# A change to a kernel

A Trainium2 kernel in raw Bass. Each change is traced through the code before it is run; then its result is given, and at the end why.

## The inputs

From the reference program:

~~~python
kernel_name = 'mk_cond_seq_d2_seqx_r2_d04e05'
~~~

The reference program's inputs, by name, type and shape:

~~~text
x: float32 [2, 2048, 512]
itok_B_34_63: int32 [2]
fside_Bx16xSxS_0: float32 [2, 16, 2048, 2048]
condB_theta: float32 [2]
condB_phi: float32 [2]
mask_Bx1xSxS_bk0: bool [2, 1, 2048, 2048]
L0_cond_W_ada: float32 [512, 1024]
L0_cond_b_ada: float32 [1024]
L0_cond_Wq: float32 [512, 512]
L0_cond_bq: float32 [512]
L0_cond_Wk: float32 [512, 512]
L0_cond_bk: float32 [512]
L0_cond_Wv: float32 [512, 512]
L0_cond_bv: float32 [512]
L0_cond_Wo: float32 [512, 512]
L0_cond_bo: float32 [512]
L0_cond_W1: float32 [512, 2048]
L0_cond_b1: float32 [2048]
L0_cond_W2: float32 [2048, 512]
L0_cond_b2: float32 [512]
L0_cond_g2: float32 [512]
L0_cond_beta2: float32 [512]
~~~

## The kernel

This version passes the check below. Parts that the changes do not touch are left out, as marked.

~~~python
import math
from contextlib import ExitStack
import numpy as np
import concourse.bass as bass
from concourse import mybir
F32 = mybir.dt.float32
F32R = mybir.dt.float32r
BF16 = mybir.dt.bfloat16
U8 = mybir.dt.uint8
I32 = mybir.dt.int32
ALU = mybir.AluOpType
ACT = mybir.ActivationFunctionType
AXIS_X = mybir.AxisListType.X
P = 128
B, S, D, F = 2, 2048, 512, 2048
H = 16
DH = D // H
DB = D // P
FB = F // P
TOK = 512
QT = TOK // P
NS = S // TOK
NU = B * NS
KB = S // P
EPS = 1e-5
MASKED = -3.0e38
R = 2 * QT
TRIPS = B * S // (R * P) * H
QSCALE = 1.0 / math.sqrt(DH)
NUM_STEPS, RESCALE = 100.0, 4000.0
# ... lines 31 to 33 left out
ROUNDER = 1.5 * 2.0**23
SIN_MAX = 3.1415925
def chain(eng, sem, base):
    count = [0]
    def link(ins):
        count[0] += 1
        ins.then_inc(sem, 1)
        eng.wait_ge(sem, base + count[0])
    link.count = count
    return link
class Streams:
    EARLY = 2
    def __init__(self, nc, sem, ctx):
        with ExitStack() as rounded:
            self.keys = rounded.enter_context(nc.sbuf_tensor("keys", [P, 2, S], F32R))
            self.queries = rounded.enter_context(nc.sbuf_tensor("queries", [P, 2, TOK], F32R))
        self.keys_again = ctx.enter_context(nc.sbuf_tensor("keys_again", [P, 2, S], F32))
        self.queries_again = ctx.enter_context(nc.sbuf_tensor("queries_again", [P, 2, TOK], F32))
        self.ring = ctx.enter_context(nc.sbuf_tensor("ring", [P, R, S], F32))
        self.penb = ctx.enter_context(nc.sbuf_tensor("penb", [P, R, S], BF16))
# ... lines 54 to 56 left out
        self.q_in = [sem(f"q_in{i}") for i in range(2)]
        self.masked = sem("masked")
class Stored:
    def __init__(self, groups, values, xm, pen, per_tile):
        self.groups, self.values, self.xm, self.pen, self.per_tile = groups, values, xm, pen, per_tile
    def all_groups(self, eng):
        for s in self.groups:
            eng.wait_ge(s, 16 + NU * self.per_tile)
        eng.wait_ge(self.values, 16 + NU * 16)
    def first_values(self, eng):
        eng.wait_ge(self.values, 16 + NS * 16)
def of_head(rows, b, h):
    group, member = b * DB + h // 4, h % 4
    return rows[bass.ds(group, 1)].rearrange("o (r m) n -> (o m) r n", m=4)[bass.ds(member, 1)].rearrange("o r n -> (o r) n")
PE_MASKED = 192
POOL_MASKED = S - PE_MASKED
def phase_a(nc, sem, streams, side, x, timestep, mask, theta, phi, W_ada, b_ada, Wq, bq, Wk, bk, Wv, bv, freqs,
            q_rows, k_rows, v_heads, xm_scratch, pen_scratch, ident, trig):
    with ExitStack() as ctx:
        def sb(name, shape, dt=F32):
            return ctx.enter_context(nc.sbuf_tensor(name, shape, dt))
# ... lines 78 to 112 left out
        bankT = [ctx.enter_context(nc.psum_tensor(f"a_T{i}", [P, TOK], F32)) for i in range(4)]
        bankG = [ctx.enter_context(nc.psum_tensor(f"a_G{i}", [P, TOK], F32)) for i in range(4)]
# ... lines 115 to 147 left out
        NG = 3 * DB
        STORES = 2 * 64
        PREFETCHED = Streams.EARLY + 2
        TURN_AFTER = 8
        LN_LINKS, PART_LINKS = 4, 2 * DB
        def by_dim(columns):
            return columns.rearrange("p (h d) -> p d h", d=DH)
        def first_tile(u):
            return isinstance(u, int) and u == 0
        def last_tile(u):
            return isinstance(u, int) and u == NU - 1
        block = ctx.enter_context(nc.Block())
        @block.gpsimd
        def _(pool):
            nc.gpsimd.memset(ident[:], 0.0).then_inc(const_ready, 1)
            pool.wait_ge(const_ready, 1)
            nc.gpsimd.affine_select(out=ident[:], in_=ident[:], compare_op=ALU.not_equal, fill=1.0,
                                    base=0, pattern=[[-1, P]], channel_multiplier=1).then_inc(const_ready, 1)
            pool.wait_ge(streams.bias_in[0], 16)
            pool.wait_ge(streams.pen_in[0], 16)
            ring, penb = streams.ring, streams.penb
            nc.gpsimd.tensor_tensor(ring[:, 0, 0:POOL_MASKED], ring[:, 0, 0:POOL_MASKED], penb[:, 0, 0:POOL_MASKED], ALU.add).then_inc(streams.masked, 1)
        @block.sync
        def _(sp):
            def row(v, n):
                return v.rearrange("(o n) -> o n", o=1).to_broadcast([P, n])
# ... lines 174 to 188 left out
            def store_xm(v):
                sp.wait_ge(xm_ready, v + 1)
                sp.dma_start(xm_scratch[bass.ds(v, 1)].rearrange("u p n -> (u p) n"),
                             xm.rearrange("p t n -> p (t n)")).then_inc(xm_stored, 16)
            def attention_tile(j):
                sp.dma_start(streams.ring[:, j, :], side[0, j * P:(j + 1) * P, :]).then_inc(streams.bias_in[j], 16)
                sp.dma_start(streams.penb[:, j, :], pen_scratch[0, :, j * S:(j + 1) * S]).then_inc(streams.pen_in[j], 16)
            def attention_head():
                sp.wait_ge(stored[0], 16 + NS * STORES)
                sp.wait_ge(pen_stored, 16 + 16)
                sp.dma_start(streams.keys[:, 0, :].bitcast(F32), of_head(k_rows, 0, 0)).then_inc(streams.k_in, 16)
                sp.dma_start(streams.queries[:, 0, :].bitcast(F32), of_head(q_rows, 0, 0)[:, 0:TOK]).then_inc(streams.q_in[0], 16)
            def store_pen(u):
                sp.wait_ge(pen_ready, u * QT + QT)
                sp.dma_start(pen_scratch[bass.ds(u, 1)].rearrange("u p n -> (u p) n"),
                             pen.rearrange("p t n -> p (t n)")).then_inc(pen_stored, 16)
            def tile(u):
                b, s = u // NS, u % NS
                for g in range(2 * DB):
# ... lines 208 to 215 left out
                    i = g % 4
                    to = k_rows if g < DB else q_rows
                    parts = (part_hi, part_lo, part_lo, part_hi) if g < DB else (part_hi, part_lo, part_hi, part_lo)
                    for n, part in enumerate(parts):
                        sp.dma_start(to[bass.ds(b * DB + i, 1), n * P:(n + 1) * P, bass.ds(s * TOK, TOK)].rearrange("o r n -> (o r) n"),
                                     part[:, i, :].bitcast(F32)).then_inc(stored[i], 16)
                if not last_tile(u):
# ... lines 223 to 233 left out
        def _(act):
            def load_x(u):
                act.dma_start(xin, x[bass.ds(u, 1)].rearrange("u (t p) n -> p (u t) n", p=P)).then_inc(x_in, 16)
            def load_mask(u):
                act.dma_start(mask_in, mask[bass.ds(u, 1)].rearrange("u (t p) n -> p (u t) n", p=P)).then_inc(mask_ld, 16)
            def permute(w, loaded):
                nc.scalar.copy(w[:].rearrange("p c (i d h) -> p (c i) d h", d=DH, h=4),
                               loaded.rearrange("p c (i h d) -> p (c i) d h", d=DH, h=4)).then_inc(by_dim_ready, 1)
            def spread(v):
                act.wait_ge(var_ready, v + 1)
                nc.scalar.activation(std[:], mean_var[:, :, 1], ACT.Sqrt, bias=eps_a[:]).then_inc(std_ready, 1)
            def store_values(u):
                b, s = u // NS, u % NS
                act.wait_ge(proj_used, u * NG + NG + 4)
                act.dma_start(v_heads[bass.ds(b * H, H), :, bass.ds(s * QT * DH, QT * DH)].rearrange("h p n -> p h n"),
                              v_out.rearrange("p h t d -> p h (t d)")).then_inc(v_stored, 16)
            def copy_turned(v):
                for c in range(DB):
                    act.wait_ge(xt_psum, v * DB + c + 1 + 4)
                    if not first_tile(v):
                        if c < DB - 1:
                            act.wait_ge(xt_free, (v - 1) * (DB - 1) + c + 1)
                        else:
                            act.wait_ge(proj_ready, v * NG)
                    nc.scalar.copy(xT[:, c, :], bankT[c][:]).then_inc(xt_ready, 1)
            def penalty(u, t):
                if t == 0:
                    act.wait_ge(mask_ld, u * 16 + 16)
                    act.wait_ge(pen_stored, u * 16 + 16)
                nc.scalar.activation(pen[:, t, :], mask_in[:, t, :], ACT.Copy, scale=MASKED).then_inc(pen_ready, 1)
# ... lines 264 to 300 left out
        def _(dve):
# ... lines 302 to 327 left out
            def ln_link(ins, v, n):
                ins.then_inc(ln_chain, 1)
                dve.wait_ge(ln_chain, v * LN_LINKS + n)
# ... lines 331 to 361 left out
            def of_batch(rows, v):
                if isinstance(v, int):
                    return rows[:, v // NS, :]
                return rows[:, bass.ds(v // NS, 1), :].rearrange("p o n -> p (o n)")
            def modulation(b):
                dve.wait_ge(ada_ready, 2 * b + (1 if b == 0 else 2))
                nc.vector.scalar_tensor_tensor(out=scale1[:, b, :], in0=bankG[2 * b][:], scalar=1.0,
                                               in1=b_ada_all[:, 0:D], op0=ALU.add, op1=ALU.add).then_inc(ada_used, 1)
                dve.wait_ge(ada_ready, 2 * b + (2 if b == 0 else 3))
                nc.vector.tensor_tensor(shift[:, b, :], bankG[2 * b + 1][:], b_ada_all[:, D:2 * D], ALU.add).then_inc(ada_used, 1)
# ... lines 372 to 409 left out
            def modulation(b):
                for half_ in range(2):
                    for c in range(DB):
                        last = nc.tensor.matmul(bankG[2 * b + half_][:], emb_wide[:, 2 * c + b, :],
                                                w_ada[:, c, half_ * D:(half_ + 1) * D], start=(c == 0), stop=(c == DB - 1))
                    last.then_inc(ada_ready, 1)
            def turn(v):
                pe.wait_ge(xm_ready, v + 1)
                for c in range(DB):
                    for t in range(QT):
                        last = nc.tensor.transpose(bankT[c][:, t * P:(t + 1) * P], xm[:, t, c * P:(c + 1) * P], ident[:])
                    last.then_inc(xt_psum, 1)
# ... lines 422 to 457 left out
class Programs:
    def __init__(self, sync, gpsimd, scalar, vector, tensor, left=None):
        self.sync, self.gpsimd, self.scalar, self.vector, self.tensor = sync, gpsimd, scalar, vector, tensor
        self.left = left
class Left:
    def __init__(self, ring, penb, probT, keys, queries, values, scores, bankT, bank_ctx,
                 masked, scored, added, exp_done, turned, pv_done, ctx_copied, ctx_stored, SCORED0, TURNED0, PV0):
        self.ring, self.penb, self.probT = ring, penb, probT
        self.keys, self.queries, self.values = keys, queries, values
        self.scores, self.bankT, self.bank_ctx = scores, bankT, bank_ctx
        self.masked, self.scored, self.added, self.exp_done, self.turned = masked, scored, added, exp_done, turned
        self.pv_done, self.ctx_copied, self.ctx_stored = pv_done, ctx_copied, ctx_stored
        self.SCORED0, self.TURNED0, self.PV0 = SCORED0, TURNED0, PV0
def phase_b(nc, sem, ctx, streams, stored, PREFETCHED, side, q_rows, k_rows, v_heads, pen_scratch, ctx_scratch, ident, sums_all, low_all):
    CH = 2
    CW = S // CH
    N = 512
    QR = KB // 4
    GROUPS = B * S // (R * P)
    NT = TRIPS * R
    UNITS = TRIPS * 2
    assert QR * P == N
    def sb(name, shape, dt=F32):
        return ctx.enter_context(nc.sbuf_tensor(name, shape, dt))
    ring, penb = streams.ring, streams.penb
    keys, queries = streams.keys, streams.queries
    values = sb("values", [P, 2, KB, DH])
    low_part = sb("low_part", [P, R])
    low = sb("low", [P, R])
# ... lines 487 to 489 left out
    scores = [ctx.enter_context(nc.psum_tensor(f"scores{i}", [P, CW], F32)) for i in range(CH)]
    bankT = [ctx.enter_context(nc.psum_tensor(f"b_T{i}", [P, N], F32)) for i in range(3)]
    bank_ctx = ctx.enter_context(nc.psum_tensor("bank_ctx", [P, TOK], F32))
    bias_in, pen_in, k_in, q_in, masked = streams.bias_in, streams.pen_in, streams.k_in, streams.q_in, streams.masked
    v_in = [sem(f"v_in{i}") for i in range(2)]
    identb_ready = sem("identb_ready")
    scored = sem("scored")
    added = sem("added")
    low_kept = sem("low_kept")
    exp_done = sem("exp_done")
    turned = sem("turned")
    out_act = sem("out_act")
    out_dve = sem("out_dve")
    pv_done = sem("pv_done")
    ctx_copied = sem("ctx_copied")
    ctx_stored = sem("ctx_stored")
    SCORED0, TURNED0, PV0 = 2 * R * CH, 4 * R, 2
    def turn_bank(t, n):
        return bankT[(0, 1, 2, 0)[n] if t % 2 == 0 else (2, 1, 0, 2)[n]]
    def sync(sp):
        def load_head(b, pair, h, first):
            it = (b * (GROUPS // B) + pair) * H + h
            for j in range(R):
                i, hh, qt = it * R + j, j // QT, j % QT
                if known(it) and j < PREFETCHED:
                    continue
                if known(it):
                    after_first_stage(sp, j)
                else:
                    sp.wait_ge(turned, i * 4 + 4)
                sp.dma_start(ring[:, j, :], side[bass.ds(b * H + h, 1), bass.ds((pair * R + j) * P, P), :].rearrange("o q k -> (o q) k")).then_inc(bias_in[j], 16)
                if first:
                    sp.dma_start(penb[:, j, :], pen_scratch[bass.ds(b * NS + pair * 2 + hh, 1), :, qt * S:(qt + 1) * S].rearrange("o p n -> (o p) n")).then_inc(pen_in[j], 16)
                if j == 0:
                    sp.wait_ge(scored, it * R * CH + R * CH)
                    sp.dma_start(keys[:, bass.ds(it % 2, 1), :].rearrange("p o n -> p (o n)").bitcast(F32),
                                 of_head(k_rows, b, h)).then_inc(k_in, 16)
                if qt == 0:
                    sp.wait_ge(scored, it * R * CH + (R + QT * (1 + hh)) * CH)
                    sp.dma_start(queries[:, hh, :].bitcast(F32),
                                 of_head(q_rows, b, h)[:, bass.ds((pair * 2 + hh) * TOK, TOK)]).then_inc(q_in[hh], 16)
        def after_first_stage(sp, j):
            if j == PREFETCHED:
                sp.wait_ge(stored.pen, 16 + NU * 16)
                sp.wait_ge(stored.xm, NU * 16)
            if j == R - 1:
                stored.all_groups(sp)
        def load_group(b, pair):
            load_head(b, pair, 0, True)
            with sp.Fori(1, H) as h:
                load_head(b, pair, h, False)
        load_group(0, 0)
        with sp.Fori(1, GROUPS) as g:
            load_group(g // (GROUPS // B), g % (GROUPS // B))
    def gpsimd(pool):
        def mask(g, h, j):
            pool.wait_ge(bias_in[j], (g * H + h) * 16 + 16)
            pool.wait_ge(pen_in[j], g * 16 + 16)
            nc.gpsimd.tensor_tensor(ring[:, j, 0:POOL_MASKED], ring[:, j, 0:POOL_MASKED], penb[:, j, 0:POOL_MASKED], ALU.add).then_inc(masked, 1)
        for j in range(1, R):
            mask(0, 0, j)
        with pool.Fori(1, H) as h:
            for j in range(R):
                mask(0, h, j)
        with pool.Fori(1, GROUPS) as g:
            with pool.Fori(0, H) as h:
                for j in range(R):
                    mask(g, h, j)
    def known(v):
        return isinstance(v, int)
    def live(number, count):
        return not known(number) or 0 <= number < count
    def need(eng, s, v):
        if not known(v) or v > 0:
            eng.wait_ge(s, v)
    def trips(eng, step, after):
        for j in range(R):
            step(0, j)
        with eng.Fori(1, TRIPS) as it:
            for j in range(R):
                step(it, j)
        after(-1)
        for j in range(R):
            step(TRIPS, j)
            after(j)
    def closing(it, j):
        return it * 2 - 2 if j < QT else it * 2 - 1
    def column(all_tiles, it, j):
        if known(it):
            return all_tiles[:, it, j:j + 1]
        return all_tiles[:, bass.ds(it, 1), j:j + 1].rearrange("p o n -> p (o n)")
    def vector(dve, after):
        nc.vector.tensor_copy(identb[:], ident[:]).then_inc(identb_ready, 1)
        def copy_quarter(it, j, n, lag):
            t, k = it * R + j - lag, (j - lag) % R
            hh, q = k // QT, k % QT
            if known(t) and t == 0 and n == 2:
                stored.all_groups(dve)
            if live(t, NT):
                dve.wait_ge(turned, TURNED0 + t * 4 + n + 1)
                if q == 0 and n == 2:
                    dve.wait_ge(pv_done, PV0 - 1 + (it * 2 if j == 2 else it * 2 + 1))
                nc.vector.tensor_copy(probT[:, hh, QR * n:QR * (n + 1), q * P:(q + 1) * P],
                                      turn_bank(k, n)[:].rearrange("p (c q) -> p c q", c=QR)).then_inc(out_dve, 1)
        def add(it, j, c):
            i = it * R + j
            if live(i, NT):
                dve.wait_ge(scored, SCORED0 + i * CH + c + 1)
                if c == 0:
                    dve.wait_ge(masked, i + 1)
                else:
                    dve.wait_ge(added, i * CH + c)
                    if j == 0:
                        need(dve, low_kept, it)
# ... lines 604 to 609 left out
        def step(it, j):
            add(it, j, 0)
            copy_quarter(it, j, 3, 3)
            add(it, j, 1)
            copy_quarter(it, j, 2, 2)
        trips(dve, step, after)
    def scalar(act, after):
        def load_values(it, hh):
            batch, h = it // (TRIPS // B), it % H
            act.dma_start(values[:, hh, :, :].rearrange("p k d -> p (k d)"),
                          v_heads[bass.ds(batch * H + h, 1)].rearrange("o p n -> (o p) n")).then_inc(v_in[hh], 16)
        act.sem_inc(ctx_stored, 16)
        stored.first_values(act)
        load_values(0, 0)
        load_values(0, 1)
        def step(it, j):
            i = it * R + j
            if live(i - 1, NT):
                k, trip = (j - 1) % R, it if j else it - 1
                act.wait_ge(added, i * CH)
                if j == 0:
                    nc.scalar.copy(low_all[:, bass.ds(trip, 1), :].rearrange("p o n -> p (o n)"), low[:]).then_inc(low_kept, 1)
                nc.scalar.activation(ring[:, k, :], ring[:, k, :], ACT.Exp, bias=low[:, k:k + 1], scale=-1.0,
                                     accum_out=column(sums_all, trip, k)).then_inc(exp_done, 1)
            if live(i - 2, NT):
# ... lines 635 to 638 left out
                for n in (0, 1):
                    act.wait_ge(turned, TURNED0 + (i - 2) * 4 + n + 1)
                    if q == 0 and n == 0:
                        act.wait_ge(pv_done, PV0 - 1 + (it * 2 if j == 2 else it * 2 + 1))
# ... lines 643 to 645 left out
            if j % QT == 1 and live(unit, UNITS):
                act.wait_ge(pv_done, PV0 + unit + 1)
                act.wait_ge(ctx_stored, unit * 16 + 16)
                nc.scalar.copy(ctxp[:], bank_ctx[:]).then_inc(ctx_copied, 1)
                if not known(it) or it < TRIPS:
                    load_values(it, hh)
            if j % QT == 2 and live(unit, UNITS):
                trip = it - 1
                act.wait_ge(ctx_copied, unit + 1)
                act.dma_start(ctx_scratch[bass.ds((trip // H) * 2 * H + hh * H + trip % H, 1)].rearrange("o p n -> (o p) n"),
                              ctxp[:]).then_inc(ctx_stored, 16)
        trips(act, step, after)
    def tensor(pe, after):
        pe.sem_inc(scored, SCORED0)
        pe.sem_inc(turned, TURNED0)
        pe.sem_inc(pv_done, PV0)
        pe.wait_ge(identb_ready, 1)
        def score(it, j, c):
            i, hh, q = it * R + j, j // QT, j % QT
            if live(i, NT):
                if j == 0 and c == 0:
                    pe.wait_ge(k_in, it * 16 + 16)
                if q == 0 and c == 0:
                    pe.wait_ge(q_in[hh], it * 16 + 16)
                need(pe, added, i * CH + c - 1)
            for n in range(CW // N):
                if n == CW // N - 1:
                    free_before_turn(it, j, c)
                if live(i, NT):
                    last = nc.tensor.matmul(scores[c][:, n * N:(n + 1) * N], queries[:, hh, q * P:(q + 1) * P],
                                            keys[:, bass.ds(it % 2, 1), c * CW + n * N:c * CW + (n + 1) * N].rearrange("p o n -> p (o n)"),
                                            start=True, stop=not (c == CH - 1 and n == CW // N - 1))
            if live(i, NT):
                if c == CH - 1:
                    pe.wait_ge(pen_in[j], (it // H) * 16 + 16)
                    last = nc.tensor.matmul(scores[c][:, CW - PE_MASKED:CW], identb[:], penb[:, j, POOL_MASKED:S],
                                            start=False, stop=True)
                last.then_inc(scored, 1)
        def free_before_turn(it, j, c):
            t = it * R + j - 2
            if live(t, NT):
                if c == 0:
                    pe.wait_ge(exp_done, t + 1)
                else:
                    need(pe, out_dve, t * 2 - 1)
        def turn(it, j, n):
# ... lines 692 to 705 left out
            if live(t, NT):
                last.then_inc(turned, 1)
        def weighed(it, j):
            unit = it * 2 - 2 if j < 2 else it * 2 - 1 if j < 6 else it * 2
            return (j - 2) % QT, unit, 1 if 2 <= j < 6 else 0
        def copied_before_weigh(it, j):
            n, unit, hh = weighed(it, j)
            if live(unit, UNITS):
                pe.wait_ge(out_act if n < 2 else out_dve, (unit * QT + QT - 1) * 2 + n % 2 + 1)
        def weigh(it, j):
            n, unit, hh = weighed(it, j)
            if live(unit, UNITS) and n == 0:
                pe.wait_ge(v_in[hh], it * 16 if j == 2 else it * 16 + 16)
                need(pe, ctx_copied, unit)
            for c in range(4):
                if live(unit, UNITS):
                    last = nc.tensor.matmul(bank_ctx[DH * c:DH * (c + 1), :], values[:, hh, QR * n + c, :],
                                            probT[:, hh, QR * n + c, :], start=(n == 0), stop=(n == 3))
            if live(unit, UNITS) and n == 3:
                last.then_inc(pv_done, 1)
        def step(it, j):
            score(it, j, 0)
            score(it, j, 1)
            turn(it, j, 0)
            turn(it, j, 1)
            weigh(it, j)
            turn(it, j, 2)
            turn(it, j, 3)
        trips(pe, step, after)
    return Programs(sync, gpsimd, scalar, vector, tensor,
                    Left(ring, penb, probT, streams.keys_again, streams.queries_again, values, scores, bankT, bank_ctx,
                         masked, scored, added, exp_done, turned, pv_done, ctx_copied, ctx_stored, SCORED0, TURNED0, PV0))
def phase_c(nc, sem, ctx, left, ctx_scratch, xm_scratch, Wo, bo, W1, b1, W2, b2, g2, beta2, out, ident, trig, sums_all, low_all,
            recip_scratch):
    CH = 2
    LAST = (TRIPS - 1) * R
    LAST_BY_TILE = 4
    def sb(name, shape, dt=F32):
        return ctx.enter_context(nc.sbuf_tensor(name, shape, dt))
    def f32(place):
        return place if place.dtype == F32 else place.bitcast(F32)
    def places(block, first, count):
        return f32(block[:, first:first + count, :]).rearrange("p r n -> p (r n)")
    ring, penb = left.ring, left.penb
    w1 = ring[:, 0:4, :]
    w2 = places(ring, 4, 4).rearrange("p (f n) -> p f n", n=D)
    wo = f32(left.keys[:, 0, :]).rearrange("p (c n) -> p c n", n=D)
    parts = places(penb, 0, 4).rearrange("p (a k n) -> p a k n", a=2, n=TOK)
    xm_in = places(penb, 4, 2).rearrange("p (t n) -> p t n", n=D)
    per_row = places(penb, 6, 1).rearrange("p (a n) -> p a n", n=TOK)
    g2_all, beta2_all = places(penb, 7, 1)[:, 0:D], places(penb, 7, 1)[:, D:2 * D]
    bo_all, b2_all = (left.queries[:, i, :] for i in range(2))
    first_parts = [parts[:, 0], parts[:, 1]] + [ring[:, i, :].rearrange("p (k n) -> p k n", n=TOK) for i in range(2)]
    first_wide = per_row.rearrange("p a (t n) -> p a t n", t=QT)
    early, late_half = (left.probT[:, i].rearrange("p k n -> p (k n)") for i in range(2))
    ctxT = early[:, 0:DB * TOK].rearrange("p (c n) -> p c n", n=TOK)
    x2 = early[:, DB * TOK:3 * DB * TOK].rearrange("p (a t n) -> p a t n", a=2, n=D)
    hn = early[:, 3 * DB * TOK:4 * DB * TOK].rearrange("p (t n) -> p t n", n=D)
    hT = late_half[:, 0:2 * DB * TOK].rearrange("p (a c n) -> p a c n", a=2, n=TOK)
    hidden = late_half[:, 2 * DB * TOK:3 * DB * TOK].rearrange("p (f n) -> p f n", n=TOK)
    y = late_half[:, 3 * DB * TOK:4 * DB * TOK].rearrange("p (t n) -> p t n", n=D)
    spare = f32(left.keys[:, 1, :])
    gate = spare[:, 0:2 * TOK].rearrange("p (a n) -> p a n", n=TOK)
    rot_a = spare[:, 2 * TOK:4 * TOK].rearrange("p (a n) -> p a n", n=D)
    rot_b = left.values[:].rearrange("p a k d -> p (a k d)").rearrange("p (a n) -> p a n", n=D)
    b1_col = sb("b1_col", [P, FB])
    b1_scaled = sb("b1_scaled", [P, FB])
    eps_c = sb("eps_c", [P, 1])
    cosines = sb("cosines", [P, B, 2])
    sines = sb("sines", [P, B, 2])
    stats = sb("stats_c", [P, QT, 6])
    mean_var = sb("mean_var_c", [P, QT, 2])
    std = sb("std_c", [P, QT])
    rstd = sb("rstd_c", [P, QT])
    acc = [bank[:] for bank in left.bankT] + [left.bank_ctx[:]]
    fore = [left.scores[0][:, i * TOK:(i + 1) * TOK] for i in range(2)]
    up = [left.scores[1][:, i * TOK:(i + 1) * TOK] for i in range(2)]
    first_fore = fore + up
    vec_in = sem("vec_in")
    wo_in, w1_in, w2_in = sem("wo_in"), sem("w1_in"), sem("w2_in")
    consts_ready = sem("consts_ready")
    bo_in = sem("bo_in")
    first_ld = [sem(f"first_ld{i}") for i in range(DB)]
    wide_ready = sem("wide_ready")
    wide_turned = sem("wide_turned")
    part_ld, xm_ld = [sem(f"part_ld{i}") for i in range(2)], sem("xm_ld")
    halved = sem("halved")
    summed = sem("summed")
    recip_chain = sem("recip_chain")
    recip_ready = sem("recip_ready")
    recip_turned = sem("recip_turned")
    recip_copied = sem("recip_copied")
    recip_stored = [sem(f"recip_stored{i}") for i in range(2)]
    ctxT_ready = sem("ctxT_ready")
    wo_done = sem("wo_done")
    x2_ready = sem("x2_ready")
    first_chain, first_var, first_std, first_hn = sem("first_chain"), sem("first_var"), sem("first_std"), sem("first_hn")
    c_chain = sem("c_chain")
    residual_ready = sem("residual_ready")
    c_var, c_std = sem("c_var"), sem("c_std")
    hn_ready = sem("hn_ready")
    h_turned = sem("h_turned")
    hT_ready = sem("hT_ready")
    up_done = sem("up_done")
    gate_ready = sem("gate_ready")
    hid_ready = sem("hid_ready")
    down_done = sem("down_done")
    acc_read = sem("acc_read")
    rotated = sem("rotated")
    y_ready = sem("y_ready")
    y_stored = [sem(f"y_stored{i}") for i in range(2)]
    def need(eng, s, v):
        if not isinstance(v, int) or v > 0:
            eng.wait_ge(s, v)
    def of(buffer, u):
        return buffer[:, bass.ds(u % 2, 1)].rearrange("p o t n -> p (o t) n")
    GROUPS = TRIPS // H
    GC = H * R
    def of_groups(all_tiles, first, count):
        return all_tiles[:, first * H:(first + count) * H, :].rearrange("p t r -> p (t r)")
    def supertiles(eng, ffn, front, late):
        for f in range(FB + 2):
            ffn(0, f)
            front(1, f)
        for f in range(FB + 2):
            ffn(1, f)
            front(2, f)
            late(0, f)
        with eng.Fori(2, NU - 1) as u:
            for f in range(FB + 2):
                ffn(u, f)
                front(u + 1, f)
                late(u - 1, f)
        for f in range(FB + 2):
            ffn(NU - 1, f)
            late(NU - 2, f)
        for t in range(QT):
            late(NU - 1, t)
    def nothing(u, f):
        return
    def sync(sp):
        def row(v):
            return v.rearrange("(o n) -> o n", o=1).to_broadcast([P, D])
        def after_scores(j):
            sp.wait_ge(left.scored, left.SCORED0 + (LAST + j + 1) * CH)
            sp.wait_ge(left.masked, LAST + j + 1)
        def after_turns(j):
            sp.wait_ge(left.turned, left.TURNED0 + (LAST + j + 1) * 4)
        def load_parts(to, v, c, signal):
            for k in range(4):
                sp.dma_start(to[DH * k:DH * (k + 1)],
                             ctx_scratch[bass.ds(v * H + 4 * c + k, 1)].rearrange("o (g d) q -> d (o g) q", d=DH)).then_inc(signal, 16)
        def load_per_row(to, group, half, c, signal):
            sp.dma_start(to, recip_scratch[bass.ds(group * H + 4 * c, 4), bass.ds(half * TOK, TOK)]
                         .rearrange("h (o n) -> h o n", o=1).to_broadcast([4, DH, TOK])).then_inc(signal, 16)
        def load_xm(v):
            sp.dma_start(xm_in, xm_scratch[bass.ds(v, 1)].rearrange("o p (t n) -> p (o t) n", n=D)).then_inc(xm_ld, 16)
        def load_w1(c):
            sp.dma_start(w1[:, c, :], W1[c * P:(c + 1) * P, :]).then_inc(w1_in, 16)
        def load_w2(c):
            sp.dma_start(w2[:, 4 * c:4 * c + 4, :], W2.rearrange("(c p) n -> p c n", p=P)[:, 4 * c:4 * c + 4, :]).then_inc(w2_in, 16)
        sp.dma_start(b1_col[:], b1.rearrange("(c p) -> p c", p=P), allow_slow_non_contiguous=True).then_inc(vec_in, 16)
        sp.wait_ge(left.scored, left.SCORED0 + LAST * CH)
        sp.dma_start(wo, Wo.rearrange("(c p) n -> p c n", p=P)).then_inc(wo_in, 16)
        sp.wait_ge(left.ctx_stored, 16 + 2 * H * 16)
        after_scores(1)
        load_parts(first_parts[0], 0, 0, first_ld[0])
        after_turns(0)
        load_parts(first_parts[2], 0, 2, first_ld[2])
        after_scores(3)
        load_parts(first_parts[1], 0, 1, first_ld[1])
        sp.dma_start(bo_all, row(bo)).then_inc(bo_in, 16)
        after_turns(1)
        load_parts(first_parts[3], 0, 3, first_ld[3])
        after_scores(5)
        load_xm(0)
        for c in (2, 3):
            after_turns(c)
            load_w1(c)
        after_scores(7)
        sp.dma_start(b2_all, row(b2)).then_inc(vec_in, 16)
        sp.dma_start(g2_all, row(g2)).then_inc(vec_in, 16)
        sp.dma_start(beta2_all, row(beta2)).then_inc(vec_in, 16)
        for c in range(4):
            after_turns(4 + c)
            load_w2(c)
        for c in range(2):
            sp.wait_ge(ctxT_ready, 3 + c)
            load_w1(c)
        def load(v):
            sp.wait_ge(left.ctx_stored, 16 + (v // 2 + 1) * (2 * H * 16))
            for c in range(DB):
                sp.wait_ge(ctxT_ready, v * DB + c - 1)
                load_parts(parts[:, c % 2], v, c, part_ld[c % 2])
                load_per_row(per_row[:, c % 2], v // 2, v % 2, c, part_ld[c % 2])
            sp.wait_ge(x2_ready, v * QT)
            load_xm(v)
        sp.wait_ge(recip_stored[0], 16)
        load(1)
        sp.wait_ge(recip_stored[1], 16)
        with sp.Fori(2, NU) as v:
            load(v)
    def gpsimd(pool):
        def add_parts(place, v, c):
            nc.gpsimd.tensor_tensor(place[:, 0:2, :], place[:, 0:2, :], place[:, 2:4, :], ALU.add).then_inc(halved, 1)
            pool.wait_ge(halved, v * DB + c + 1)
            nc.gpsimd.tensor_tensor(place[:, 0, :], place[:, 0, :], place[:, 1, :], ALU.add).then_inc(summed, 1)
        def context(v, c):
            pool.wait_ge(part_ld[c % 2], (v - 1) * 160 + (c // 2) * 80 + 80)
            add_parts(parts[:, c % 2], v, c)
            pool.wait_ge(summed, v * DB + c + 1)
            if c == 0:
                pool.wait_ge(wo_done, v * QT)
            nc.gpsimd.tensor_tensor(ctxT[:, c, :], parts[:, c % 2, 0, :], per_row[:, c % 2], ALU.mult).then_inc(ctxT_ready, 1)
        def finish(u, t):
            pool.wait_ge(rotated, u * QT + t + 1)
            nc.gpsimd.tensor_tensor(rot_a[:, t % 2, :], rot_a[:, t % 2, :], rot_b[:, t % 2, :], ALU.add).then_inc(y_ready, 1)
            pool.wait_ge(y_ready, u * QT + t + 1)
            pool.dma_start(out[bass.ds(u, 1), t * P:(t + 1) * P, :].rearrange("o p n -> (o p) n"),
                           rot_a[:, t % 2, :]).then_inc(y_stored[t % 2], 16)
        for c in range(DB):
            pool.wait_ge(first_ld[c], 64)
            add_parts(first_parts[c], 0, c)
        pool.wait_ge(first_hn, QT)
        for c in range(DB):
            context(1, c)
        def between(v):
            context(v, 0)
            context(v, 1)
            finish(v - 2, 0)
            finish(v - 2, 1)
            context(v, 2)
            finish(v - 2, 2)
            context(v, 3)
            finish(v - 2, 3)
        with pool.Fori(2, NU) as v:
            between(v)
        for u in (NU - 2, NU - 1):
            for t in range(QT):
                finish(u, t)
        for i in range(2):
            pool.wait_ge(y_stored[i], NU * QT // 2 * 16)
    def keep_rows(act, recip_rows, first, count, n):
        act.wait_ge(recip_turned, n)
        nc.scalar.copy(of_groups(low_all, first, count), recip_rows[:, first * GC:(first + count) * GC]).then_inc(recip_copied, 1)
        act.wait_ge(recip_copied, n)
        act.dma_start(recip_scratch[first * H:(first + count) * H, :].rearrange("(g h) (j q) -> (h j) g q", h=H, q=P),
                      of_groups(low_all, first, count).rearrange("p (g q) -> p g q", q=P)).then_inc(recip_stored[n - 1], 16)
    def widen(act, c):
        act.wait_ge(recip_ready, 1)
        need(act, wide_turned, c - 1)
        nc.scalar.copy(first_wide[:, c % 2].rearrange("p t (h d) -> p t h d", d=DH),
                       sums_all[:, 4 * c:4 * c + 4, 0:QT].rearrange("p h (t o) -> p t h o", o=1).to_broadcast([P, QT, 4, DH])).then_inc(wide_ready, 1)
    def scalar_between(act, j):
        if j == 0:
            widen(act, 0)
            widen(act, 1)
        if j == 3:
            keep_rows(act, up[0], 0, 1, 1)
            widen(act, 2)
            widen(act, 3)
    def scalar(act):
        for t in range(QT):
            act.wait_ge(first_var, t + 1)
            nc.scalar.activation(std[:, t:t + 1], mean_var[:, t, 1:2], ACT.Sqrt, bias=eps_c[:]).then_inc(first_std, 1)
        for c in range(DB):
            act.wait_ge(h_turned, c + 1)
            nc.scalar.copy(hT[:, 0, c, :], acc[c]).then_inc(hT_ready, 1)
        def front(v, f):
            if isinstance(v, int) and v == 1 and f == 4:
                keep_rows(act, fore[0], 1, GROUPS - 1, 2)
            if f == 10:
                act.wait_ge(c_var, v)
                nc.scalar.activation(std[:], mean_var[:, :, 1], ACT.Sqrt, bias=eps_c[:]).then_inc(c_std, 1)
            if FB - DB <= f < FB:
                c = f - (FB - DB)
                act.wait_ge(h_turned, v * DB + c + 1)
                nc.scalar.copy(hT[:, bass.ds(v % 2, 1), c, :].rearrange("p o n -> p (o n)"), fore[c % 2]).then_inc(hT_ready, 1)
        def ffn(u, f):
            if isinstance(u, int) and u == 0 and f == 0:
                act.wait_ge(consts_ready, 1)
            if f < FB:
                act.wait_ge(up_done, u * FB + f + 1)
                act.wait_ge(hid_ready, u * FB + f + 3)
                nc.scalar.activation(gate[:, f % 2, :], up[f % 2], ACT.Sigmoid, scale=1.702,
                                     bias=b1_scaled[:, f:f + 1]).then_inc(gate_ready, 1)
        supertiles(act, ffn, front, nothing)
    def divisors(dve, undefined, first, count, n):
        cols = slice(first * GC, (first + count) * GC)
        sums = of_groups(sums_all, first, count)
        nc.vector.tensor_scalar(undefined[:, cols], of_groups(low_all, first, count), 2.0, 0.0, ALU.mult, ALU.mult)
        nc.vector.reciprocal(sums, sums).then_inc(recip_chain, 1)
        dve.wait_ge(recip_chain, n)
        nc.vector.tensor_tensor(sums, sums, undefined[:, cols], ALU.add).then_inc(recip_ready, 1)
    def vector_between(dve, j):
        if j == -1:
            dve.wait_ge(left.added, TRIPS * R * CH)
            divisors(dve, fore[1], 0, 1, 1)
    def vector(dve):
        LINKS = 6
        def first_front():
            def link(ins):
                count[0] += 1
                ins.then_inc(first_chain, 1)
                dve.wait_ge(first_chain, count[0])
            count = [0]
            def context(c):
                dve.wait_ge(summed, c + 1)
                dve.wait_ge(wide_turned, c + 1)
                nc.vector.tensor_tensor(ctxT[:, c, :], first_fore[c], first_parts[c][:, 0, :], ALU.mult).then_inc(ctxT_ready, 1)
            nc.vector.memset(eps_c[:], EPS)
            for b in range(B):
                for k in range(2):
                    nc.vector.tensor_copy(sines[:, b, k:k + 1], trig[:, 8 + 2 * k + b:9 + 2 * k + b])
                    nc.vector.tensor_copy(cosines[:, b, k:k + 1], trig[:, 12 + 2 * k + b:13 + 2 * k + b])
            dve.wait_ge(left.pv_done, left.PV0 + 2 * TRIPS - 1)
            for c in range(DB):
                context(c)
            dve.wait_ge(bo_in, 16)
            dve.wait_ge(xm_ld, 16)
            for t in range(QT):
                last = nc.vector.tensor_tensor(xm_in[:, t, :], xm_in[:, t, :], bo_all, ALU.add)
            link(last)
            dve.wait_ge(vec_in, 64)
            nc.vector.tensor_scalar(b1_scaled[:], b1_col[:], 1.702, None, ALU.mult).then_inc(consts_ready, 1)
            for t in range(QT):
                dve.wait_ge(wo_done, t + 1)
                nc.vector.tensor_tensor(x2[:, 0, t, :], first_fore[t], xm_in[:, t, :], ALU.add).then_inc(x2_ready, 1)
                dve.wait_ge(x2_ready, t + 1)
                dve.nop(nofuse=True)
                link(nc.vector.bn_stats(stats[:, t, :], x2[:, 0, t, :]))
                dve.nop(nofuse=True)
                nc.vector.bn_aggr(mean_var[:, t, :], stats[:, t, :]).then_inc(first_var, 1)
                dve.wait_ge(first_std, t + 1)
                link(nc.vector.reciprocal(rstd[:, t:t + 1], std[:, t:t + 1]))
                link(nc.vector.tensor_scalar(hn[:, t, :], x2[:, 0, t, :], mean_var[:, t, 0:1], rstd[:, t:t + 1], ALU.subtract, ALU.mult))
                link(nc.vector.tensor_tensor(hn[:, t, :], hn[:, t, :], g2_all, ALU.mult))
                nc.vector.tensor_tensor(hn[:, t, :], hn[:, t, :], beta2_all, ALU.add).then_inc(first_hn, 1)
        def first_residual(t):
            nc.vector.tensor_tensor(x2[:, 0, t, :], x2[:, 0, t, :], b2_all, ALU.add).then_inc(residual_ready, 1)
        def front(v, f):
            def link(ins, n):
                ins.then_inc(c_chain, 1)
                dve.wait_ge(c_chain, v * LINKS + n)
            x2_v = of(x2, v)
            if isinstance(v, int) and v == 1 and f in (2, 3, 9, 13):
# ... lines 1052 to 1091 left out
        def ffn(u, f):
            if f < FB:
                dve.wait_ge(gate_ready, u * FB + f + 1)
                dve.wait_ge(down_done, u * FB + f + 1)
                nc.vector.scalar_tensor_tensor(out=hidden[:, f % 4, :], in0=up[f % 2], scalar=b1_col[:, f:f + 1],
                                               in1=gate[:, f % 2, :], op0=ALU.add, op1=ALU.mult).then_inc(hid_ready, 1)
            if isinstance(u, int) and u == 0 and f == FB + 1:
                dve.wait_ge(residual_ready, QT)
            if f == FB + 1 and not (isinstance(u, int) and u == NU - 1):
                dve.wait_ge(down_done, u * FB + FB + 4)
                for t in range(QT):
                    add_rest(u, t)
        def add_rest(u, t):
            nc.vector.tensor_tensor(y[:, t, :], acc[t], of(x2, u)[:, t, :], ALU.add).then_inc(acc_read, 1)
        def late(u, t):
            if t < QT:
                if isinstance(u, int) and u == NU - 1:
                    dve.wait_ge(down_done, u * FB + FB - LAST_BY_TILE + t + 5)
                    add_rest(u, t)
                dve.wait_ge(acc_read, u * QT + t + 5)
                need(dve, y_stored[t % 2], u * 32 + (t // 2) * 16)
                pairs = y[:, t, :].rearrange("p (n k e) -> p n k e", k=2, e=2)
                to_a = rot_a[:, t % 2, :].rearrange("p (n k e) -> p n k e", k=2, e=2)
                to_b = rot_b[:, t % 2, :].rearrange("p (n k e) -> p n k e", k=2, e=2)
                for k in range(2):
                    cos_k = cosines[:, bass.ds(u // NS, 1), k:k + 1].rearrange("p o n -> p (o n)")
                    sin_k = sines[:, bass.ds(u // NS, 1), k:k + 1].rearrange("p o n -> p (o n)")
                    nc.vector.tensor_scalar(to_a[:, :, k, :], pairs[:, :, k, :], cos_k, None, ALU.mult)
                    nc.vector.tensor_scalar(to_b[:, :, k, 0], pairs[:, :, k, 1], sin_k, None, ALU.mult)
                    last = nc.vector.tensor_scalar(to_b[:, :, k, 1], pairs[:, :, k, 0], sin_k, -1.0, ALU.mult, ALU.mult)
                last.then_inc(rotated, 1)
# ... lines 1123 to 1127 left out
    def turn_recip(pe, recip_rows, first, count, n):
        pe.wait_ge(recip_ready, n)
        for g in range(first, first + count):
            last = nc.tensor.transpose(recip_rows[:, g * GC:(g + 1) * GC], of_groups(sums_all, g, 1), ident[:])
        last.then_inc(recip_turned, 1)
    def tensor_between(pe, j):
        if j == 2:
            turn_recip(pe, up[0], 0, 1, 1)
        if j in (2, 4):
            if j == 4:
                pe.wait_ge(recip_copied, 1)
            for c in (j - 2, j - 1):
                pe.wait_ge(wide_ready, c + 1)
                for t in range(QT):
                    last = nc.tensor.transpose(first_fore[c][:, t * P:(t + 1) * P], first_wide[:, c % 2, t, :], ident[:])
                last.then_inc(wide_turned, 1)
    def tensor(pe):
        def first_wo(t):
            for c in range(DB):
                last = nc.tensor.matmul(first_fore[t], ctxT[:, c, t * P:(t + 1) * P], wo[:, c, :], start=(c == 0), stop=(c == DB - 1))
            last.then_inc(wo_done, 1)
        def first_turn(t):
            pe.wait_ge(first_hn, t + 1)
            for c in range(DB):
                last = nc.tensor.transpose(acc[c][:, t * P:(t + 1) * P], hn[:, t, c * P:(c + 1) * P], ident[:])
                if t == QT - 1:
                    last.then_inc(h_turned, 1)
# ... lines 1155 to 1179 left out
        def ffn(u, f):
# ... lines 1181 to 1183 left out
            if f < FB:
                pe.wait_ge(hid_ready, u * FB + f + 3)
                for c in range(DB):
                    last = nc.tensor.matmul(up[f % 2], w1[:, c, f * P:(f + 1) * P], hT[:, bass.ds(u % 2, 1), c, :].rearrange("p o n -> p (o n)"),
                                            start=(c == 0), stop=(c == DB - 1))
                last.then_inc(up_done, 1)
# ... lines 1190 to 1210 left out
        first_wo(2)
        pe.wait_ge(left.ctx_copied, 2 * TRIPS)
        first_turn(0)
        first_wo(3)
# ... lines 1215 to 1218 left out
def build(nc, a, out):
    q_rows = nc.dram_tensor("q_rows", (B * DB, 4 * P, S), F32, kind="Internal").ap()
    k_rows = nc.dram_tensor("k_rows", (B * DB, 4 * P, S), F32, kind="Internal").ap()
    v_heads = nc.dram_tensor("v_heads", (B * H, P, KB * DH), F32, kind="Internal").ap()
    xm_scratch = nc.dram_tensor("xm_scratch", (NU, P, QT * D), F32, kind="Internal").ap()
    pen_scratch = nc.dram_tensor("pen_scratch", (NU, P, QT * S), BF16, kind="Internal").ap()
    recip_scratch = nc.dram_tensor("recip_scratch", (TRIPS, R * P), F32, kind="Internal").ap()
    ctx_scratch = nc.dram_tensor("ctx_scratch", (NU * H, P, TOK), F32, kind="Internal").ap()
    with ExitStack() as ctx:
        def sem(name):
            return ctx.enter_context(nc.semaphore(name))
        ident = ctx.enter_context(nc.sbuf_tensor("ident", [P, P], F32))
        sums_all = ctx.enter_context(nc.sbuf_tensor("sums_all", [P, TRIPS, R], F32))
        low_all = ctx.enter_context(nc.sbuf_tensor("low_all", [P, TRIPS, R], F32))
        trig = ctx.enter_context(nc.sbuf_tensor("trig", [P, 16], F32))
        streams = Streams(nc, sem, ctx)
        stored, prefetched = phase_a(nc, sem, streams, a["fside_Bx16xSxS_0"], a["x"], a["itok_B_34_63"], a["mask_Bx1xSxS_bk0"], a["condB_theta"], a["condB_phi"],
                a["L0_cond_W_ada"], a["L0_cond_b_ada"], a["L0_cond_Wq"], a["L0_cond_bq"], a["L0_cond_Wk"], a["L0_cond_bk"],
                a["L0_cond_Wv"], a["L0_cond_bv"], a["freqs"], q_rows, k_rows, v_heads, xm_scratch, pen_scratch,
                ident, trig)
        attention = phase_b(nc, sem, ctx, streams, stored, prefetched, a["fside_Bx16xSxS_0"], q_rows, k_rows, v_heads, pen_scratch, ctx_scratch, ident, sums_all, low_all)
        final = phase_c(nc, sem, ctx, attention.left, ctx_scratch, xm_scratch, a["L0_cond_Wo"], a["L0_cond_bo"], a["L0_cond_W1"],
                        a["L0_cond_b1"], a["L0_cond_W2"], a["L0_cond_b2"], a["L0_cond_g2"], a["L0_cond_beta2"], out, ident, trig,
                        sums_all, low_all, recip_scratch)
        scalar_between, vector_between, tensor_between = final.left
        block = ctx.enter_context(nc.Block())
        @block.sync
        def _(sp):
            attention.sync(sp)
            final.sync(sp)
        @block.gpsimd
        def _(pool):
            attention.gpsimd(pool)
            final.gpsimd(pool)
        @block.scalar
        def _(act):
            attention.scalar(act, lambda j: scalar_between(act, j))
            final.scalar(act)
        @block.vector
        def _(dve):
            attention.vector(dve, lambda j: vector_between(dve, j))
            final.vector(dve)
        @block.tensor
        def _(pe):
            attention.tensor(pe, lambda j: tensor_between(pe, j))
            final.tensor(pe)
_VECTORS = ["itok_B_34_63", "condB_theta", "condB_phi"] + ["L0_cond_" + n for n in
            ("W_ada", "b_ada", "Wq", "bq", "Wk", "bk", "Wv", "bv", "Wo", "bo", "W1", "b1", "W2", "b2", "g2", "beta2")]
def kernel(**inputs):
# ... lines 1268 to 1278 left out
    aps = {n: nc.dram_tensor(f"in_{n}", v.shape, _mybir.dt.from_np(v.dtype), kind="ExternalInput").ap() for n, v in arrays.items()}
    out = nc.dram_tensor("out_0", (NU, TOK, D), _mybir.dt.float32, kind="ExternalOutput").ap()
# ... lines 1281 to 1284 left out
~~~

## The check

Each version is built for the chip and then run in the instruction-level simulator with its race detector on. The run must end, and the outputs must be finite and agree with the reference within bounds. A version can fail by a data race, a semaphore race, a deadlock, NaN or inf, wrong values, a read of memory that it has not written, or a refusal by the build. The simulator fills memory that was never written with NaN and refuses most reads of bytes that still belong to an earlier tile.

## Change 1, to the kernel above

~~~diff
--- before.py
+++ after.py
@@ -843,18 +843,22 @@
             late(NU - 1, t)
     def nothing(u, f):
         return
+    def is_scored(eng, j):
+        eng.wait_ge(left.scored, left.SCORED0 + (LAST + j + 1) * CH)
+        eng.wait_ge(left.masked, LAST + j + 1)
+    def is_turned(eng, j):
+        eng.wait_ge(left.turned, left.TURNED0 + (LAST + j + 1) * 4)
+    def load_parts(eng, to, v, c, signal):
+        for k in range(4):
+            eng.dma_start(to[DH * k:DH * (k + 1)],
+                         ctx_scratch[bass.ds(v * H + 4 * c + k, 1)].rearrange("o (g d) q -> d (o g) q", d=DH)).then_inc(signal, 16)
     def sync(sp):
         def row(v):
             return v.rearrange("(o n) -> o n", o=1).to_broadcast([P, D])
         def after_scores(j):
-            sp.wait_ge(left.scored, left.SCORED0 + (LAST + j + 1) * CH)
-            sp.wait_ge(left.masked, LAST + j + 1)
+            is_scored(sp, j)
         def after_turns(j):
-            sp.wait_ge(left.turned, left.TURNED0 + (LAST + j + 1) * 4)
-        def load_parts(to, v, c, signal):
-            for k in range(4):
-                sp.dma_start(to[DH * k:DH * (k + 1)],
-                             ctx_scratch[bass.ds(v * H + 4 * c + k, 1)].rearrange("o (g d) q -> d (o g) q", d=DH)).then_inc(signal, 16)
+            is_turned(sp, j)
         def load_per_row(to, group, half, c, signal):
             sp.dma_start(to, recip_scratch[bass.ds(group * H + 4 * c, 4), bass.ds(half * TOK, TOK)]
                          .rearrange("h (o n) -> h o n", o=1).to_broadcast([4, DH, TOK])).then_inc(signal, 16)
@@ -867,16 +871,8 @@
         sp.dma_start(b1_col[:], b1.rearrange("(c p) -> p c", p=P), allow_slow_non_contiguous=True).then_inc(vec_in, 16)
         sp.wait_ge(left.scored, left.SCORED0 + LAST * CH)
         sp.dma_start(wo, Wo.rearrange("(c p) n -> p c n", p=P)).then_inc(wo_in, 16)
-        sp.wait_ge(left.ctx_stored, 16 + 2 * H * 16)
-        after_scores(1)
-        load_parts(first_parts[0], 0, 0, first_ld[0])
-        after_turns(0)
-        load_parts(first_parts[2], 0, 2, first_ld[2])
         after_scores(3)
-        load_parts(first_parts[1], 0, 1, first_ld[1])
         sp.dma_start(bo_all, row(bo)).then_inc(bo_in, 16)
-        after_turns(1)
-        load_parts(first_parts[3], 0, 3, first_ld[3])
         after_scores(5)
         load_xm(0)
         for c in (2, 3):
@@ -896,7 +892,7 @@
             sp.wait_ge(left.ctx_stored, 16 + (v // 2 + 1) * (2 * H * 16))
             for c in range(DB):
                 sp.wait_ge(ctxT_ready, v * DB + c - 1)
-                load_parts(parts[:, c % 2], v, c, part_ld[c % 2])
+                load_parts(sp, parts[:, c % 2], v, c, part_ld[c % 2])
                 load_per_row(per_row[:, c % 2], v // 2, v % 2, c, part_ld[c % 2])
             sp.wait_ge(x2_ready, v * QT)
             load_xm(v)
@@ -923,6 +919,15 @@
             pool.wait_ge(y_ready, u * QT + t + 1)
             pool.dma_start(out[bass.ds(u, 1), t * P:(t + 1) * P, :].rearrange("o p n -> (o p) n"),
                            rot_a[:, t % 2, :]).then_inc(y_stored[t % 2], 16)
+        pool.wait_ge(left.ctx_stored, 16 + 2 * H * 16)
+        is_scored(pool, 1)
+        load_parts(pool, first_parts[0], 0, 0, first_ld[0])
+        is_scored(pool, 3)
+        load_parts(pool, first_parts[1], 0, 1, first_ld[1])
+        is_turned(pool, 0)
+        load_parts(pool, first_parts[2], 0, 2, first_ld[2])
+        is_turned(pool, 1)
+        load_parts(pool, first_parts[3], 0, 3, first_ld[3])
         for c in range(DB):
             pool.wait_ge(first_ld[c], 64)
             add_parts(first_parts[c], 0, c)
~~~

### Trace

1. Hunks in order.
 - Hunk 1: `is_scored`, `is_turned` and `load_parts` move up to the body of `phase_c` and take an engine. `after_scores` and `after_turns` in `sync` wrap them. Semaphores `left.scored`, `left.masked`, `left.turned`; DRAM `ctx_scratch`.
 - Hunk 2: the sync program drops its `ctx_stored` wait, `after_scores(1)`, `after_turns(0)`, `after_turns(1)` and the four calls that fill `first_parts[0..3]`.
 - Hunk 3: `load(v)` calls `load_parts(sp, ...)`.
 - Hunk 4: the pool program, before its first `add_parts` loop, gets the `ctx_stored` wait and four guarded loads into `first_parts[0..3]` on `first_ld[0..3]`.

2. Names. The helpers read `left`, `LAST`, `CH`, `DH`, `H` and `ctx_scratch`; all are module constants, parameters of `phase_c` or locals set above them. `sync` and `gpsimd` are both printed in full, and every call in them has the new argument list: `load_parts(sp, parts[:, c % 2], v, c, part_ld[c % 2])` and `load_parts(pool, first_parts[0], 0, 0, first_ld[0])`. The closures run only when the final block is traced, after all names exist. Closed.

3. Constants. GROUPS = 4096/1024 = 4, TRIPS = 64, R = 8, LAST = 63*8 = 504, SCORED0 = 32, TURNED0 = 32, CH = 2.

4. Is the source data of the moved loads in DRAM? The scalar program raises `ctx_stored` by 16 with `act.sem_inc(ctx_stored, 16)`, then by 16 per unit. Its copy of each unit waits `ctx_stored >= unit*16 + 16`, so stores are one at a time and no later store can fill an earlier count. Pool waits 16 + 2*16*16 = 528, which is units 0 to 31, trips 0 to 15. Those write rows `(trip // H)*2*H + hh*H + trip % H`, rows 0 to 31. The loads read rows 4c+k, 0 to 15. Closed by `pool.wait_ge(left.ctx_stored, 16 + 2 * H * 16)`.

5. Is `first_parts[0]` free? `parts[:, 0]` is 4*512 fp32 = 8192 bytes, and one penb slot is 2048 bf16 = 4096 bytes, so it covers slots 0 and 1. Their last readers are the PE matmuls with `penb[:, j, POOL_MASKED:S]` for tiles 504 and 505 and pool's own masks of them. `is_scored(pool, 1)` waits scored >= 32 + 506*2 = 1044 and masked >= 506. The PE reader of slot j precedes or carries the second scored increment of tile j (`last.then_inc(scored, 1)` after that matmul). Pool's own reads matter because its DMA is asynchronous to the Q7 cores; the masked wait is a completion wait on them. Closed.

6. `first_parts[1]` covers slots 2 and 3; `is_scored(pool, 3)` waits 32 + 508*2 = 1048 and masked >= 508. Closed the same way.

7. `first_parts[2]` and `[3]` are ring slots 0 and 1. The last accesses are mask, add, `ACT.Exp` in place, then the PE transposes. `is_turned(pool, 0)` waits 32 + 505*4 = 2052 and `is_turned(pool, 1)` waits 2056, the fourth turn of tiles 504 and 505. The printed `tensor` step issues turns 0 to 3 of each tile, and `free_before_turn` puts `exp_done >= t + 1` before them; exp waits on `added`, and added on `masked`. The bodies of `turn` and `add` are partly left out, but the same counts guard the reload of each slot in `load_head` (`sp.wait_ge(turned, i * 4 + 4)`). The chain covers all earlier users of the slot.

8. Can pool's queue now deadlock? Pool reaches the new waits only after all 512 masks. These need `bias_in` and `pen_in` from the attention loads on sync, which need stored, turned and scored, none raised by pool's later code. Tile 505's turns come at step (63, 3), before any `after(j)`. The tail waits of `tensor_between` are on `recip_ready`, `recip_copied` and `wide_ready`, from vector and scalar; none asks for `summed`. `ctx_stored >= 528` was met about trip 16. The scored/turned order 1, 3, 0, 1 only alters which wait blocks longest, as PE advances regardless. No cycle found.

9. What did the dropped waits cover on sync? `wo` goes to keys slot 0 behind `scored >= 32 + 504*2`, untouched by the edit. `bo_all` is queries slot 0, whose last reader is tile 507; `after_scores(3)` stays before it. `load_xm(0)` to penb 4,5 stays behind `after_scores(5)`. W1 chunks 2 and 3 are behind `after_turns(2)` and `(3)`, which exceed the removed turns 0 and 1. `load(v)` has its own `ctx_stored` wait.

10. W1 chunks 0 and 1 overwrite ring slots 0 and 1, now filled by the pool queue. Is that write ordered with sync's? Sync waits `ctxT_ready >= 3`: vector `context(2)` waits `summed >= 3`, raised by pool after `pool.wait_ge(first_ld[2], 64)`. So the chain is DMA, add, product, reload. Chunk 1 needs 4 and follows `first_ld[3]`.

11. `load(1)` refills `parts[:, 0]` at `ctxT_ready >= 1*4 + 0 - 1 = 3` and `parts[:, 1]` at 4. Contexts 0 and 1 are then finished, hence their pool DMAs too. The two queues never have writes to the same half in flight together.

12. Semaphore counts. Each `first_ld[c]` receives four DMAs of 16, only from pool, and is waited at 64, the full total, so partial engine completions cannot pass it. `part_ld` keeps 4*16 + 16 = 80 per load, only from sync. Closed.

13. Legality of the pool DMA. Destination is 32 partitions by 4 by 512 in fp32 and partitions come from dim 0; source is fp32 DRAM, viewed as 32 by 4 by 512 with a contiguous last dim. There is no cast, no transpose and no PSUM. Each is 128 runs of 2 KiB; the DMA page warns of descriptor overflow on the Pool queue for complex patterns, and this is a small one. Pool already issues DMAs in `finish`. Vector work may delay descriptor generation through the shared port, which costs time only.

14. Did another engine lean on knowledge passed through the old sync issue? `summed` now carries pool's own waits: ctx 528, scored 1048, masked 508, turned 2056. That equals the strongest set sync held when it issued the last part load. The vector first front adds a `pv_done` wait before writing `ctxT` in probT. Nothing is lost.

15. Weighing. Every moved load keeps its source wait and its slot wait, and sync's remaining loads have their own or stronger waits. The riskiest new access is pool's DMA into penb slots 0 and 1, which its own masks read; the `masked` half of `is_scored(pool, 1)` closes it. The left-out parts of `turn` and `front` are not touched. The forecast is that the change holds.

Verdict before the run: it passes the check (chance of passing: 93 in 100).

### Result

The version passed the check.

## Why change 1 passed

A near version failed with a data race:

~~~text
RaceCondition: Single-core race (core 0)
WRITE(queries_again) without proper synchronization with prior op READ(queries) which is PE instruction #13127, but this WRITE is only synchronized with PE instructions through #13123. The current op is SDMA packets on HWDGE queue of SP (qSPDynamicHW) engines 0,1,2,3,4,5,6,7,8,9,10,11,12,13,14,15 (#1021 on engine 0).
Prior Instruction I-4283 :  PE Matmult wait:S[out_dve]>=R[PE_tmp_4132] out=[dt.float32@scores1_set+512:[[1024, 128], [1, 512]]] in=[dt.float32r@keys_set:R[PE_tmp_4173][[4096, 128], [1, 512]], dt.float32r@queries_set+256:[[1024, 128], [1, 128]]] start_tensor_calc=True stop_tensor_calc=False tile_size=(128, 128) tile_position=(0, 0) 
[cut]
~~~

From that version to this one:

~~~diff
--- before.py
+++ after.py
@@ -872,4 +872,5 @@
         sp.wait_ge(left.scored, left.SCORED0 + LAST * CH)
         sp.dma_start(wo, Wo.rearrange("(c p) n -> p c n", p=P)).then_inc(wo_in, 16)
+        after_scores(3)
         sp.dma_start(bo_all, row(bo)).then_inc(bo_in, 16)
         after_scores(5)
~~~

The change empties `sync` of the part loads between the `wo` DMA and `sp.dma_start(bo_all, row(bo))`. All their waits but `after_scores(3)` went with them, so an unrelated write that sheltered behind one could easily have been bared. `bo_all` is `left.queries[:, 0, :]` in `queries_again`, the same bytes as `queries` slot 0, whose last PE readers are tiles 504 to 507. The kept `after_scores(3)` holds the DMA until `scored` is 32 + 508*2 = 1048.

The near version lacks only that line. The wait left there is `left.SCORED0 + LAST * CH` = 1040, which covers tiles up to 503. The message names the pair: the SP write to `queries_again` against matmul #13127, reading `queries_set+256` into `scores1_set+512`. That is q = 2, c = 1, n = 1, so tile 506, with order known only through #13123. Likely #13123 is the last turn of tile 503, known through the `turned` wait of the last ring load and issued before tile 506's scores.

The moved loads carry their own waits to `pool`. The rule, from the code and the message, is that a DMA overwriting aliased bytes last read by another engine's instruction needs its own queue's wait to reach past that reader; `pool`'s waits do not order `sync`'s DMAs unless `sync` waits on something that follows from them, as in step 10.

The trace in hindsight. The forecast was right. Step 9 decided it: "`bo_all` is queries slot 0, whose last reader is tile 507; `after_scores(3)` stays before it", the exact line whose absence failed the near version. One attribution in step 13 is false: the warning of descriptor overflow on the Pool queue for complex patterns stands on the Trainium skill's page on debugging hangs, not on its DMA page. The forecast does not depend on it. The recounts agree: 528, 1040, 1044, 1048, 2052, 2056, and 128 runs per DMA, so 512 for the four DMAs of one part load.

Step 5's list of the last readers of penb slots 0 and 1, and step 7's chain through the add and the turns, lean on bodies of `add` and `turn` partly left out; the passing run settles those for the checker. It also settles the deadlock doubt of step 8 in the simulator. Descriptor generation on the Pool queue, step 13, was not run on a chip.

To carry over. When loads move from one queue to another, list each remaining DMA on the old queue that writes aliased memory and recount which wait on that queue still reaches past the last reader of those bytes.
